# A change to a kernel

A Trainium2 kernel in Tile for eight cores. Each change is traced through the code before it is run; then its result is given, and at the end why.

## The inputs

From the reference program:

~~~python
kernel_name = 'mk_cond_seq_d2_seqx_r4_20015c'
~~~

The reference program's inputs, by name, type and shape, before any split over the cores:

~~~text
x: bfloat16 [8, 512, 288]
cond_1152: bfloat16 [8, 288]
L0_cond_P: bfloat16 [288, 64]
L0_cond_W: bfloat16 [2016, 288]
L0_cond_b: bfloat16 [2016]
L1_cond_w_adaln: bfloat16 [288, 1728]
L1_cond_b_adaln: bfloat16 [1728]
L1_cond_w_qkv: bfloat16 [288, 864]
L1_cond_b_qkv: bfloat16 [864]
L1_cond_w_proj: bfloat16 [288, 288]
L1_cond_b_proj: bfloat16 [288]
L1_cond_w_gate: bfloat16 [288, 4]
L1_cond_w1: bfloat16 [4, 288, 1152]
L1_cond_b1: bfloat16 [4, 1152]
L1_cond_w2: bfloat16 [4, 1152, 288]
L1_cond_b2: bfloat16 [4, 288]
~~~

## The kernel

This version passes the check below. Parts that the changes do not touch are left out, as marked.

~~~python
import numpy as np
from concourse import mybir
import concourse.bass as bass
F = mybir.dt.float32
BF = mybir.dt.bfloat16
H = mybir.dt.float16
I32 = mybir.dt.int32
A = mybir.AluOpType
AF = mybir.ActivationFunctionType
AX = mybir.AxisListType
PSUM = bass.MemoryType.PSUM
C8 = ("core_a", "core_b", "hbm")
NEWTON = 5
PRE = 3
# ... lines 15 to 29 left out
def kernel(tc, ins, outs):
# ... lines 31 to 39 left out
    with tc.tile_pool(name="res", bufs=1) as res, tc.tile_pool(name="wk", bufs=2) as wk:
# ... lines 41 to 109 left out
        on = res.tile([128, 4, 288], H, name="on")
# ... lines 111 to 135 left out
        def mod_columns(psp, tag, stage, ms=(0, 1, 2), **kw):
            if 0 in ms:
                R["mc"] = psp.tile([128, 6], F, name="mc_ps", tag=tag, **kw)
            mc = R["mc"]
            for vi in range(2):
                v6 = (0, 1, 3, 4)[2 * stage + vi]
                for m in ms:
# ... lines 143 to 145 left out
                    for k in range(3):
                        kk = 97 if k == 2 else 96
                        if stage == 0 or m < 2:
                            mm(mc[0:w, ci:ci + 1], lhsT=wada[0:kk, k, col:col + w], rhs=R["sO"][0:kk, k:k + 1],
                               start=(k == 0), stop=(k == 2))
                        else:
                            for r in range(4):
                                mm(mc[32 * r:32 * r + 32, ci:ci + 1], lhsT=wada[0:kk, k, col:col + 32],
# ... lines 154 to 156 left out
            if stage == 0:
                S.copy(modc[0:96, 0:3], mc[0:96, 0:3])
                S.activation(modc[0:96, 3:6], mc[0:96, 3:6], AF.Identity, bias=ones_f[0:96, 0:1])
            else:
                V.tensor_copy(modc[:, 6:9], mc[:, 0:3])
                V.tensor_scalar(out=modc[:, 9:12], in0=mc[:, 3:6], scalar1=1.0, scalar2=None, op0=A.add)
# ... lines 163 to 216 left out
        def k_proj(g, hT, psp, tag, bufs, h=None):
# ... lines 218 to 225 left out
        def q_proj(g, h, psp, tag, bufs, on_act=False):
# ... lines 227 to 235 left out
        with tc.tile_pool(name="p1", bufs=2) as p1, \
             tc.tile_pool(name="ps1", bufs=1, space=PSUM) as ps1:
# ... lines 238 to 241 left out
            def at(t, fn):
                plan.append((t, seq[0], fn))
                seq[0] += 1
# ... lines 245 to 296 left out
            at(10.5, p_early)
            at(11.0, v_a)
            at(11.2, v_b)
            at(14.0, v_c)
            at(15.9, v_d)
            at(38.0, p_late)
# ... lines 303 to 338 left out
            def n_h1():
# ... lines 340 to 343 left out
                m_ps = ps1.tile([64, 64], F, name="m_ps", tag="ch2")
                mm(m_ps[:], lhsT=idf, rhs=idm3, start=True, stop=False)
                R["T"], R["mps"] = T_sb, m_ps
            def n_h2(half=False):
                def f():
                    Cm, m_ps = R["C"], R["mps"]
                    mm(m_ps[:], lhsT=Cm[:], rhs=R["T"][:], start=False, stop=True)
                    x_ps = ps1.tile([64, 64], F, name="x_ps", tag="xp")
# ... lines 352 to 370 left out
            def w_early_b():
# ... lines 372 to 374 left out
                R["wah"] = p1.tile([64, 128], H, name="waWWh", bufs=1)
                S.copy(R["wah"][:], w_ps[:])
            def n_xt(nm):
                def f():
                    xt_ps = ps1.tile([64, 64], F, name=nm + "xt", tag="xp")
                    mm(xt_ps[:], lhsT=R["X"][:], rhs=R["C"][:], start=True, stop=True)
                    XT = p1.tile([64, 64], F, name=nm + "XT", bufs=1)
                    S.copy(XT[:], xt_ps[:])
                    R[nm] = XT
                    R["X5b"] = p1.tile([64, 64], H, name="X5b", bufs=1)
                    G.tensor_copy(R["X5b"][:], XT[:])
                return f
            def n_w(nm, full):
                def f():
                    XT, PT = R[nm], R["PT"]
                    w_ps = ps1.tile([64, 128], F, name=nm + "w", tag="xp")
                    mm(w_ps[:, 0:64], lhsT=PT[:, 0:64], rhs=XT[:], start=True, stop=True)
                    mm(w_ps[:, 64:128], lhsT=XT[:], rhs=PT[:, 0:64], start=True, stop=True)
                    WWh = p1.tile([64, 128], H, name=nm + "WWh", bufs=1)
                    S.copy(WWh[:], w_ps[:])
                    R[nm + "h"] = WWh
                    if full:
                        WW = p1.tile([64, 128], F, name="WW", bufs=1)
                        S.copy(WW[:], w_ps[:])
                        R["WW"] = WW
                return f
            at(13.5, n_gram)
            at(15.35, n_pt)
            at(15.95, n_pth)
            at(15.3, n_init)
            def x_t(k, half):
                def f():
                    if half == 0:
                        if k == 0:
                            R["xT"] = p1.tile([96, 3, 512], BF, name="xT", bufs=1)
                        R["xt"] = ps1.tile([96, 512], BF, name="xt", tag="mi")
                    xt = R["xt"]
                    for c in (2 * half, 2 * half + 1):
                        T.transpose(out=xt[:, 128 * c:128 * c + 128], in_=x_sb[:, c, 96 * k:96 * k + 96], identity=identb[:])
                    if half == 1:
                        S.copy(R["xT"][:, k, :], xt[:])
                return f
            def x_stats(c):
                def f():
                    if c == 0:
                        R["st0"] = p1.tile([128, 4, 6], F, name="st0", bufs=1)
                        R["mv0"] = p1.tile([128, 4, 2], F, name="mv0", bufs=1)
                        R["m2"] = p1.tile([128, 4], F, name="m2x", bufs=1)
                        R["var0"] = p1.tile([128, 4], F, name="var0", bufs=1)
                    V.bn_stats(out=R["st0"][:, c, :], in_=x_sb[:, c, :])
                    V.bn_aggr(out=R["mv0"][:, c, :], in_=R["st0"][:, c, :])
                    if c == 3:
                        G.tensor_tensor(out=R["m2"][:], in0=R["mv0"][:, :, 0], in1=R["mv0"][:, :, 0], op=A.add)
                        G.tensor_scalar(out=R["var0"][:], in0=R["mv0"][:, :, 1], scalar1=1e-6, scalar2=None, op0=A.add)
                return f
            HS = 0.95
            t = 16.3
            for it in range(NEWTON - 1):
                if it == 2:
                    at(t - 0.1, w_early_a)
                    at(t + 0.45, w_early_b)
                at(t, n_h1)
                at(t + 0.01, x_stats(it))
                at(t + HS, n_h2(it == 1))
                if it < 3:
                    at(t + 0.02, x_t(it, 0))
                    at(t + HS + 0.05, x_t(it, 1))
                t += 2 * HS
            def n_check():
                d_ = p1.tile([64, 64], F, name="mchk", bufs=1)
                G.tensor_tensor(out=d_[:], in0=R["M"][:], in1=idm3, op=A.subtract)
                G.tensor_tensor(out=d_[:], in0=d_[:], in1=idf, op=A.subtract)
                G.tensor_tensor(out=d_[:], in0=d_[:], in1=d_[:], op=A.mult)
                R["mchk"] = d_
            def n_check2():
                mx_ = p1.tile([64, 1], F, name="mchx", bufs=1)
                V.tensor_reduce(out=mx_[:], in_=R["mchk"][:], axis=AX.X, op=A.add)
                V.tensor_scalar(out=okq[:, 0:1], in0=mx_[:], scalar1=3e-5, scalar2=None, op0=A.is_le)
            at(t + 0.6, n_check)
            at(35.59, n_check2)
            at(t, n_xt("wb"))
            at(24.2, n_w("wb", True))
            t_w = 25.9
# ... lines 458 to 464 stand in the diff
                else:
                    mm(s_ps[:], lhsT=identh[0:64, 0:64], rhs=R[key][:], start=True, stop=False)
                state["s_ps"] = s_ps
            def sweep(key, lowout, last=False, ahead=None):
                def f():
                    if not state:
                        src = R[key]
                    else:
                        if "s_ps" not in state:
                            start_w(key)
                        s_ps = state.pop("s_ps")
                        Ln, Un = state["L"], state["U"]
                        mm(s_ps[:, 0:64], lhsT=Ln[:], rhs=Un[:], start=False, stop=False)
                        mm(s_ps[:, 64:128], lhsT=Un[:], rhs=Ln[:], start=False, stop=True)
                        if ahead:
                            start_w(ahead)
                        src = s_ps
                    v_ = p1.tile([64, 1], F, name="v_", tag="v_", bufs=3)
                    jk = p1.tile([64, 64], F, name="junk2", tag="junk")
                    V.tensor_tensor_reduce(out=jk[:], in0=src[:, 0:64], in1=idf, op0=A.mult, op1=A.add,
                                           scale=0.5, scalar=-0.5, accum_out=v_[:])
                    state["vp"], state["v"] = state.get("v"), v_
                    if last:
                        return
                    dt = H if lowout else F
                    Un = p1.tile([64, 64], dt, name="Un", tag="Un" + str(lowout))
                    V.tensor_tensor(out=Un[:], in0=src[:, 0:64], in1=mU, op=A.mult)
                    hp = p1.tile([64, 1], F, name="hp", tag="hp")
                    V.tensor_scalar(out=hp[:], in0=v_[:], scalar1=-0.5, scalar2=v_[:, 0:1], op0=A.is_ge, op1=A.add)
                    rr = p1.tile([64, 1], F, name="rr", tag="rr")
                    V.reciprocal(rr[:], hp[:])
                    Ln = p1.tile([64, 64], dt, name="Ln", tag="Ln" + str(lowout))
                    V.scalar_tensor_tensor(out=Ln[:], in0=src[:, 64:128], scalar=rr[:, 0:1], in1=mL, op0=A.mult, op1=A.mult)
# ... lines 498 to 504 stand in the diff
                at(ts, sweep("wbh", i < N16 - 1, ahead="wbh" if i < N16 - 1 else "WW"))
                ts += SWEEP
            for i in range(N32):
                at(ts, sweep("WW", False, last=(i == N32 - 1), ahead="WW" if i < N32 - 1 else None))
                ts += SWEEP + 0.6
            t_s = ts
            def e_a():
                Au = R["Au"]
                Am = p1.tile([64, 64], F, name="Am", bufs=1)
                stt(Am[:], Au[:], 0.5 / (1 << SQ), mU, op1=A.mult)
                R["Am"] = Am
                G.tensor_copy(w1_sb[0:1, 0, :, 0:1], Au[0:1, 1:5].rearrange("p (e o) -> p e o", o=1))
                G.tensor_copy(w1r[:, 0, 0:1], zcol[:])
                G.tensor_copy(w2_sb[0:1, 0:36:9, 0:1], Au[0:1, 1:5].rearrange("p (e o) -> p e o", o=1))
                for e in range(4):
                    SY.dma_start(out=w1_sb[:, :, e, :], in_=ins["L1_cond_w1"][e, 0:256].rearrange("(k p) n -> p k n", p=128))
                for r in range(4):
                    SY.dma_start(out=w1r[32 * r:32 * r + 32, :, :], in_=ins["L1_cond_w1"][:, 256:288, :].rearrange("e p n -> p e n"))
                for e in range(4):
                    SY.dma_start(out=w2_sb[:, 9 * e:9 * e + 9, :], in_=ins["L1_cond_w2"][e].rearrange("(m p) n -> p m n", p=128))
            def e_a2():
                Am = R["Am"]
                at_ps = ps1.tile([64, 64], F, name="at_ps", tag="ex")
                T.transpose(out=at_ps[:], in_=Am[:], identity=idf)
                B = p1.tile([64, 64], F, name="B", bufs=1)
                nB = p1.tile([64, 64], F, name="nB", bufs=1)
                V.tensor_tensor(out=B[:], in0=Am[:], in1=at_ps[:], op=A.subtract)
                V.tensor_tensor(out=nB[:], in0=at_ps[:], in1=Am[:], op=A.subtract)
                R["B"], R["nB"] = B, nB
            def e_b():
                B, nB = R["B"], R["nB"]
                B2 = p1.tile([64, 64], F, name="B2", bufs=1)
                e_ps = ps1.tile([64, 128], F, name="e_ps0", tag="ex")
                mm(e_ps[:, 0:64], lhsT=nB[:], rhs=B[:], start=True, stop=True)
                S.copy(B2[:], e_ps[:, 0:64])
                R["B2"] = B2
            def e_c():
                B, B2 = R["B"], R["B2"]
                e_ps = ps1.tile([64, 128], F, name="e_ps1", tag="ex")
                mm(e_ps[:, 0:64], lhsT=B2[:], rhs=B[:], start=True, stop=True)
                mm(e_ps[:, 64:128], lhsT=B2[:], rhs=B2[:], start=True, stop=True)
                B34 = p1.tile([64, 128], F, name="B34", bufs=1)
                S.copy(B34[:], e_ps[:])
                q1 = p1.tile([64, 64], F, name="q1", bufs=1)
                e0 = p1.tile([64, 64], F, name="e0", bufs=1)
                o0 = p1.tile([64, 64], F, name="o0", bufs=1)
                LL = p1.tile([64, 128], F, name="LL", bufs=1)
                B3 = B34[:, 0:64]
                B2q = p1.tile([64, 64], F, name="B2q", bufs=1)
                B2e = p1.tile([64, 64], F, name="B2e", bufs=1)
                B3o = p1.tile([64, 64], F, name="B3o", bufs=1)
                S.activation(B2q[:], B2[:], AF.Copy, scale=1.0 / 720)
                S.activation(B2e[:], B2[:], AF.Copy, scale=0.5)
                S.activation(B3o[:], B3, AF.Copy, scale=1.0 / 6)
                G.tensor_tensor(out=q1[:], in0=B2q[:], in1=id24, op=A.add)
                G.tensor_tensor(out=e0[:], in0=B2e[:], in1=idf, op=A.add)
                G.tensor_tensor(out=o0[:], in0=B3o[:], in1=B[:], op=A.add)
                G.tensor_tensor(out=LL[:, 0:64], in0=e0[:], in1=o0[:], op=A.add)
                G.tensor_tensor(out=LL[:, 64:128], in0=e0[:], in1=o0[:], op=A.subtract)
                R["B34"], R["q1"], R["LL"] = B34, q1, LL
            def e_d1():
                B, B34, q1 = R["B"], R["B34"], R["q1"]
                B3, B4 = B34[:, 0:64], B34[:, 64:128]
                qe = p1.tile([64, 64], F, name="qe", bufs=1)
                qo = p1.tile([64, 64], F, name="qo", bufs=1)
                QQ = p1.tile([64, 128], F, name="QQ", bufs=1)
                stt(qo[:], B3, 120.0 / 5040, B[:])
                stt(qe[:], B4, 1.0 / 40320, q1[:])
                stt(QQ[:, 0:64], qo[:], 1.0 / 120, qe[:])
                stt(QQ[:, 64:128], qo[:], -1.0 / 120, qe[:])
                R["QQ"] = QQ
            def e_d2():
                e_ps = ps1.tile([64, 128], F, name="e_ps2", tag="ex")
                mm(e_ps[:], lhsT=R["B34"][:, 64:128], rhs=R["QQ"][:], start=True, stop=True)
                RR = p1.tile([64, 128], F, name="RR", tag="RR")
                V.tensor_tensor(out=RR[:], in0=e_ps[:], in1=R["LL"][:], op=A.add)
                R["RR"] = RR
            def e_q(last):
                def f():
                    RR = R["RR"]
                    e_ps = ps1.tile([64, 128], F, name="e_ps3", tag="ex")
                    if not last:
                        mm(e_ps[:, 0:64], lhsT=RR[:, 64:128], rhs=RR[:, 0:64], start=True, stop=True)
                    mm(e_ps[:, 64:128], lhsT=RR[:, 0:64], rhs=RR[:, 64:128], start=True, stop=True)
                    if last:
                        FT = res.tile([64, 64], F, name="FT")
                        V.tensor_tensor(out=FT[:], in0=e_ps[:, 64:128], in1=idf, op=A.subtract)
                        R["FT"] = FT
                    else:
                        RRn = p1.tile([64, 128], F, name="RRn", tag="RR")
                        S.copy(RRn[:], e_ps[:])
                        R["RR"] = RRn
                return f
            at(24.11, e_a)
            at(24.3, e_a2)
            at(25.945, e_b)
            at(25.95, e_c)
            at(27.52, e_d1)
            at(29.17, e_d2)
            te = 30.72
            for q in range(SQ):
                at(te if q < SQ - 1 else 39.34, e_q(q == SQ - 1))
                te += SWEEP
            def a_so():
                S.activation(sO[0:96, :].unsqueeze(2), R["scT"][:, :, bass.ds(pid, 1)], AF.Copy, scale=0.5)
                sOb = fr.tile([97, 3, 128], H, name="sOb")
                S.copy(sOb[:], sO[:].unsqueeze(2).to_broadcast([97, 3, 128]))
                R["sO"], R["sOb"] = sO, sOb
            def a_bt():
                bc_ps = ps1.tile([128, 8], BF, name="bc_ps", tag="mi2")
                T.transpose(out=bc_ps[:, 0:4], in_=bq_r[:].rearrange("g j d -> g (j d)"), identity=identb[0:4, 0:4])
                T.transpose(out=bc_ps[:, 4:8], in_=bk_r[:].rearrange("g j d -> g (j d)"), identity=identb[0:4, 0:4])
                S.activation(bcol[:, 0:4], bc_ps[:, 0:4], AF.Copy, scale=hd)
                S.copy(bcol[:, 4:8], bc_ps[:, 4:8])
            def a_b1():
                b1_ps = ps1.tile([128, 36], BF, name="b1_ps", tag="mi2")
                T.transpose(out=b1_ps[:], in_=b1_r[:], identity=identb[0:36, 0:36])
                S.copy(b1c[:], b1_ps[:])
            def a_bv():
                bv_ps = ps1.tile([96, 4], F, name="bv_ps", tag="mi2")
                for k in range(3):
                    mm(bv_ps[:, k:k + 1], lhsT=bv_1[0:1, 96 * k:96 * k + 96], rhs=ones1[0:1, 0:1], start=True, stop=True)
                S.copy(bvT[0:96, :], bv_ps[:, 0:3])
# ... lines 628 to 634 stand in the diff
            def x_y(k):
                def f():
                    if k == 0:
                        R["yps"] = ps1.tile([64, 512], F, name="y_ps", tag="mc")
                    mm(R["yps"][:], lhsT=P_sb[:, k, :], rhs=R["xT"][:, k, :], start=(k == 0), stop=(k == 2))
                    if k == 2:
                        R["Y0"] = res.tile([64, 512], H, name="Y0")
                        S.copy(R["Y0"][:], R["yps"][:])
                return f
            def x_z():
                X5b = R["X5b"]
                z_ps = ps1.tile([64, 512], F, name="z_ps", tag="mc")
                mm(z_ps[:], lhsT=X5b[:], rhs=R["Y0"][:], start=True, stop=True)
                zT = p1.tile([64, 512], H, name="zT", bufs=1)
                S.copy(zT[:], z_ps[:])
                R["zT"] = zT
            def x_u():
                R["UT"] = p1.tile([64, 289], H, name="UT", bufs=1)
                ut_ps = ps1.tile([64, 289], F, name="ut_ps", tag="ch2")
                mm(ut_ps[:], lhsT=R["X5b"][:], rhs=R["PTh"][:], start=True, stop=True)
                S.copy(R["UT"][:], ut_ps[:])
            for k in range(3):
                at((27.51, 30.76, 37.2)[k], x_y(k))
            at(35.57, x_u)
            def x_pre(c):
                def f():
                    r_ps = ps1.tile([128, 288], F, name="r_ps", tag=("ch", "ch2", "mi", "mi2")[c])
                    mm(r_ps[:], lhsT=identb[:], rhs=x_sb[:, c, :], start=True, stop=False)
                    R.setdefault("rps", []).append(r_ps)
                return f
            def x_rotate():
                for c in range(2):
                    x_pre(c)()
                x_z()
                sg0 = p1.tile([64, 1], F, name="sg0", bufs=1)
                sg = p1.tile([64, 1], F, name="sg", bufs=1)
                V.tensor_scalar(out=sg0[:], in0=state["v"][:], scalar1=-0.5, scalar2=-2.0, op0=A.is_ge, op1=A.mult)
                FTs = p1.tile([64, 64], H, name="FTs", bufs=1)
                stt(FTs[:], R["FT"][:], sg0[:, 0:1], R["FT"][:])
                V.tensor_scalar(out=sg[:], in0=sg0[:], scalar1=1.0, scalar2=None, op0=A.add)
                fv_ps = ps1.tile([64, 289], F, name="fv_ps", tag="sw")
                mm(fv_ps[:], lhsT=FTs[:], rhs=R["UT"][:], start=True, stop=True)
                for c in range(2, 4):
                    x_pre(c)()
                FV = p1.tile([64, 289], H, name="FV", bufs=1)
                V.tensor_scalar(out=FV[:], in0=fv_ps[:], scalar1=sg[:, 0:1], scalar2=None, op0=A.mult)
                dm = ps1.tile([128, 4], F, name="dm_ps", tag="sw")
                for c in range(4):
                    mm(dm[:, c:c + 1], lhsT=R["zT"][:, 128 * c:128 * c + 128], rhs=FV[:, 288:289], start=True, stop=True)
                for c in range(4):
                    mm(R["rps"][c][:], lhsT=R["zT"][:, 128 * c:128 * c + 128], rhs=FV[:, 0:288], start=False, stop=True)
                    S.copy(x_rot[:, c, :], R["rps"][c][:])
                t_ = p1.tile([128, 4], F, name="t_", bufs=1)
                mean = p1.tile([128, 4], F, name="mean", bufs=1)
                rs = p1.tile([128, 4], F, name="rs", bufs=1)
                V.tensor_tensor(out=t_[:], in0=dm[:], in1=R["m2"][:], op=A.add)
                V.tensor_tensor(out=t_[:], in0=dm[:], in1=t_[:], op=A.mult)
                V.tensor_tensor(out=rs[:], in0=R["var0"][:], in1=t_[:], op=A.subtract)
                G.tensor_tensor(out=rs[:], in0=rs[:], in1=nhalf[:], op=A.pow)
                V.tensor_tensor(out=mean[:], in0=dm[:], in1=R["mv0"][:, :, 0], op=A.add)
                layernorm1(p1, ps1, ("xp", "ex"), mean, rs)
                k_proj(0, hT, ps1, "sw", 1, h=0)
                q_proj(0, 0, ps1, "mc", 1, on_act=True)
                dv = p1.tile([64, 2], F, name="dv", bufs=1)
                G.tensor_tensor(out=dv[:, 0:1], in0=state["v"][:], in1=state["vp"][:], op=A.subtract)
                G.tensor_scalar(out=dv[:, 1:2], in0=state["v"][:], scalar1=0.5, scalar2=None, op0=A.add)
                G.tensor_tensor(out=dv[:], in0=dv[:], in1=dv[:], op=A.mult)
                G.tensor_scalar(out=dv[:, 0:1], in0=dv[:, 0:1], scalar1=9.0, scalar2=1e-13, op0=A.mult, op1=A.add)
                G.tensor_tensor(out=okd[:], in0=dv[:, 1:2], in1=dv[:, 0:1], op=A.subtract)
            for m in range(3):
                at((29.18, 32.36, 33.96)[m], mods(m))
            at(max(t_s, te) + 0.2, x_rotate)
            with tc.manual_schedule(engines={ET.PE, ET.Activation, ET.DVE, ET.Pool}):
                for _, _, fn in sorted(plan, key=lambda p: (p[0], p[1])):
                    fn()
        def exact_rotation(pf, psf):
            big = 1e15
            Wm = pf.tile([64, 128], F, name="Wm")
            Uf = pf.tile([64, 64], F, name="Uf")
            Lf = pf.tile([64, 64], F, name="Lf")
# ... lines 715 to 1140 left out
~~~

## The check

Each version is built for the chip and then run in the instruction-level simulator with its race detector on. The run must end, and the outputs must be finite and agree with the reference within bounds. A version can fail by a data race, a semaphore race, a deadlock, NaN or inf, wrong values, a read of memory that it has not written, or a refusal by the build. The simulator fills memory that was never written with NaN and refuses most reads of bytes that still belong to an earlier tile. Tile gives a tile its slot at its first write; tiles of one tag take their slots in the order in which the code first writes them, while other ready work may be reordered; a deadlock over slots is found when the kernel is built.

## Change 1, to the kernel above

~~~diff
--- before.py
+++ after.py
@@ -458,7 +458,7 @@
             state = {}
             def start_w(key):
                 state["n"] = state.get("n", 0) + 1
-                tag = "sw" if state["n"] % 2 else ("ch2" if key == "wah" else "xp")
+                tag = "sw" if state["n"] % 2 else ("mc" if key == "wah" else "xp")
                 s_ps = ps1.tile([64, 128], F, name="s_ps", tag=tag)
                 if key == "WW":
                     mm(s_ps[:], lhsT=idf, rhs=R["WW"][:], start=True, stop=False)
@@ -498,7 +498,7 @@
                     state["L"], state["U"] = Ln, Un
                 return f
             for i in range(PRE):
-                at((21.1, 22.98, 24.12)[i], sweep("wah", True, ahead="wah" if 0 < i < PRE - 1 else None))
+                at((21.1, 22.5, 23.6)[i], sweep("wah", True, ahead="wah" if 0 < i < PRE - 1 else None))
             ts = 25.9
             ts = max(ts, t_w)
             for i in range(N16):
@@ -628,7 +628,7 @@
                 R["bvT"] = bvT
             def mods(m):
                 return lambda: mod_columns(ps1, "ch", 0, (m,))
-            at(27.516, a_so)
+            at(14.9, a_so)
             at(24.42, a_bt)
             at(27.515, a_b1)
             at(35.58, a_bv)
~~~

### Trace

1. Hunk by hunk:
   - `start_w` takes PSUM tag "mc" in place of "ch2" when `state["n"]` is even and the key is "wah". The tile is [64,128] F, 512 bytes per partition.
   - The three PRE sweeps go from 21.1, 22.98, 24.12 to 21.1, 22.5, 23.6. They touch `v_`, `junk`, `UnTrue`, `hp`, `rr`, `LnTrue`, tag "sw" and the tag above.
   - `a_so` goes from 27.516 to 14.9. It reads `R["scT"]`, writes `sO[0:96, :]` and `sOb`, and sets `R["sO"]`, `R["sOb"]`.

2. The plan is sorted by time and then by sequence number, and four engines run under `manual_schedule`. A slot wait whose release is emitted later could therefore become a cycle. Newton starts are 16.3, 18.2, 20.1, 22.0. `n_h1` opens `m_ps` in "ch2" at each start. `n_h2` closes it 0.95 later, the last pair being 22.0 and 22.95.

3. Sweep trips by hand:
   - i=0 at 21.1: `state` is empty, so `src = R["wah"]`. `w_early_b`, at 20.1 + 0.45 = 20.55, has written it. No PSUM tile is opened and `ahead` is None.
   - i=1 at 22.5: "s_ps" is absent, so `start_w` sets n=1, tag "sw". After the two matmuls, `ahead="wah"` sets n=2, now tag "mc".
   - i=2 at 23.6: it pops the "mc" tile, accumulates, and reads it through `src`. `ahead` is None.
   - First main sweep at 25.9: n=3 takes "sw", and n=4 is key "wbh" and takes "xp", as before.

4. Would trip 1 at 22.5 collide with the open `m_ps`? With "ch2" it would, since the first write of n=2 would come before `n_h2` at 22.95 reads the old tile. The new tag avoids that bank. Do two accumulation groups then share a bank? `m_ps` is in "ch2" and n=2 in "mc", and live tiles have separate banks. The Trainium skill says a `first_mm` clears bits only in its own bank and quadrants, so the open partial sums survive.

5. Is "mc" free from 22.5 to 23.6? The printed users are `y_ps`, first written at 27.51, then `z_ps` in `x_rotate`, and later the `q_proj` call. All follow sweep 2, whose DVE reads release the tile. `y_ps` is [64,512] F, 2048 bytes, so the bank already holds more than the new 512. Earlier users, if any, are in lines left out; the printed entries there end at 15.95, and `w_early_a` at 20.0 is drained by 20.55.

6. Is "sw" free at 22.5? n=1 is the only printed opening near it. Its reads in trip 1 are emitted before n=3 at 25.9. `Un` and `Ln` of trip 0 precede trip 1, and those of trip 1 precede trip 2. `v_` has three buffers, and the order of the sweeps is unchanged. `n_xt` at 23.9 and `n_w` at 24.2 use "xp", which no PRE sweep takes. The values computed are the same.

7. Has `scT` been written by 14.9? `a_so` begins `S.activation(sO[0:96, :].unsqueeze(2), R["scT"][:, :, bass.ds(pid, 1)]`. Producers in the printed plan can be `p_early` 10.5, `v_a` 11.0, `v_b` 11.2, `n_gram` 13.5, `v_c` 14.0 or code before the plan; `v_d` at 15.9 would be too late. The body that sets `R["scT"]` is left out, so the printed lines show no late producer but do not exclude one.

8. Other effects of `a_so`: `S.copy(sOb[:], sO[:]...)` reads row 96 as well, which `a_so` does not write. That row's writer is left out. `sOb` goes into `fr` under its own default name, now live longer; no printed tile uses that tag. Readers of `R["sO"]` start with `mods(0)` at 29.18, so an earlier write reaches them unchanged. Both operands are SBUF tiles and the ScalarE forms are those already used. An input whose producer stands earlier in the plan but finishes late would only delay that queue.

9. Weighing: the tag and time moves fit together, and no printed tile holds "mc" across 22.5 to 23.6. The riskiest access is the read of `R["scT"]` at 14.9; the printed order allows a producer up to `v_c` at 14.0, without showing it. A late producer would end in a refused build or an unwritten read. The forecast is that the version passes, with that reservation.

Verdict before the run: it passes the check (chance of passing: 71 in 100).

### Result

The version passed the check.

## Why change 1 passed

A near version deadlocked:

~~~text
concourse.bass_interp.DeadlockException: Deadlock detected!
Tile s_ps_377 (needed by I-378, InstMatmult from kernel.py::466) is waiting for a slot of tag 'ch2' of pool 'ps1' (bufs=1); all of that tag's slots are held by m_ps_367.
If the tiles on a line above must be live at the same time, raise bufs= for their tag or give some of them another tag.
Core 0, ins I-390, InstMatmult from kernel.py::350 deadlocked waiting for instruction I-378, InstMatmult from kernel.py::466 to start in instruction I-390
Core 0, ins I-392, InstMatmult from kernel.py::352 deadlocked waiting for instruction I-390, InstMatmult from kernel.py::350 to start in instruction I-392
[cut]
~~~

From that version to this one:

~~~diff
--- before.py
+++ after.py
@@ -459,5 +459,5 @@
             def start_w(key):
                 state["n"] = state.get("n", 0) + 1
-                tag = "sw" if state["n"] % 2 else ("ch2" if key == "wah" else "xp")
+                tag = "sw" if state["n"] % 2 else ("mc" if key == "wah" else "xp")
                 s_ps = ps1.tile([64, 128], F, name="s_ps", tag=tag)
                 if key == "WW":
@@ -629,5 +629,5 @@
             def mods(m):
                 return lambda: mod_columns(ps1, "ch", 0, (m,))
-            at(27.516, a_so)
+            at(14.9, a_so)
             at(24.42, a_bt)
             at(27.515, a_b1)
~~~

The place most likely to break is the look-ahead tile that sweep trip 1, now at 22.5, opens through `ahead="wah"`. At that point `state["n"]` is 2, so the even branch picks the tag. The last Newton pair runs `n_h1` at 22.0, which opens `m_ps` in "ch2", and `n_h2` at 22.95, whose matmul closes it.

The near version had the sweep at 22.5 but kept "ch2". Its message shows the cycle: `s_ps_377` waits for the "ch2" slot (bufs=1) held by `m_ps_367`, while I-390, the `n_h2` matmul into `m_ps`, waits for I-378 to start. Under `manual_schedule` the PE order places `start_w`'s matmul before `n_h2`, so the slot could never be released.

In this version `("mc" if key == "wah" else "xp")` sends that tile to another slot. The next printed user of "mc" is `y_ps` at 27.51, after sweep trip 2 at 23.6 has read the tile. The original times also kept "ch2" safe: trip 1 stood at 22.98, after 22.95.

The rule comes from the message and the code: a one-slot tag cannot be reopened, in fixed engine order, ahead of an instruction of the same engine that the release of its holder needs. The `a_so` move also differs between the two versions, but the printed part of the message does not involve it.

On a chip. No chip run of this version is shown, and a pass in the simulator leaves that open.

The trace in hindsight. Step 4 decided it: it placed the n=2 opening at 22.5 before `n_h2` at 22.95, and the near version's message names that pair. Step 5 closed the new tag on the printed users. One remark in step 5 is wrong, without harm to the forecast: the printed entries whose lines are left out do not end at 15.95, since `p_late` stands at 38.0 and parts of `n_h1` and `n_h2`, up to 22.95, are left out too. 

Steps 5, 7 and 8 rested partly on left-out lines: earlier users of "mc", the producer of `R["scT"]`, and the writer of row 96 of `sO`. The pass settles those doubts for the simulator: the early read of `scT` and the whole-`sO` copy met neither unwritten bytes nor a deadlock. Step 9's alternative of a late producer did not occur.

To carry over. When a manually scheduled step that opens a one-slot PSUM tile moves earlier, compare its new time with the release of that tag's current holder; if the tag changes too, check the new tag's holders over the whole life of the tile.
